# A change to a kernel

A Trainium2 kernel in raw Bass. Each change is traced through the code before it is run; then its result is given, and at the end why.

## The inputs

From the reference program:

~~~python
kernel_name = 'mk_flamingo_gated_d2_seqx_r4_d2bd43'
~~~

The reference program's inputs, by name, type and shape:

~~~text
x: float32 [128, 128, 256]
ctx_1024: float32 [128, 128, 256]
mask_BxSxS2_ik1: int32 [128, 128, 128]
g_xattn: float32 [2]
g_ffn: float32 [2]
L0_ffn_kernel: bfloat16 [256, 256]
L0_ffn_input_scale: float32 [1]
L0_ffn_kernel_scale: float32 [1]
L0_ffn_bias: bfloat16 [256]
L1_xattn_Wq: float32 [256, 256]
L1_xattn_bq: float32 [256]
L1_xattn_Wk: float32 [256, 256]
L1_xattn_bk: float32 [256]
L1_xattn_Wv: float32 [256, 256]
L1_xattn_bv: float32 [256]
L1_xattn_Wo: float32 [256, 256]
L1_xattn_bo: float32 [256]
L1_ffn_weight: float32 [256, 256]
L1_ffn_gamma: float32 [256]
L1_ffn_beta: float32 [256]
~~~

## The kernel

This version passes the check below. Parts that the changes do not touch are left out, as marked.

~~~python
from contextlib import ExitStack
import concourse.bass as bass
from concourse import mybir
FP32 = mybir.dt.float32
BF16 = mybir.dt.bfloat16
I32 = mybir.dt.int32
U32 = mybir.dt.uint32
ALU = mybir.AluOpType
ACT = mybir.ActivationFunctionType
AX = mybir.AxisListType
P = 128
D = 256
H = 16
DH = D // H
G = 4
HG = H // G
DC = D // P
VW = DH + 1
RING = 4
UNROLL = 2 * RING
EPS = 1e-5
SCALE = float(DH) ** -0.5
MASKED = -float(2 ** 100)
ROUND = 1.5 * 2.0 ** 23
F8_ROUND = 1.5 * 2.0 ** 20
F8_LEAST = 2.0 ** -6
F8_MOST = 448.0
F8_UP = 9.0 / 8.0 * 2.0 ** 119
# ... lines 29 to 32 left out
def build(nc, x, ctx, mask, g_xattn, g_ffn, f8_kernel, in_scale, kernel_scale, f8_bias,
          wq, bq, wk, bk, wv, bv, wo, bo, w_tern, gamma, beta, out):
    NB = x.shape[0]
# ... lines 36 to 42 left out
    with stack:
        def sb(name, shape, dt):
            return stack.enter_context(nc.sbuf_tensor(name, shape, dt))
# ... lines 46 to 49 left out
        X = sb("X", [P, NB * D], FP32)
        identf = sb("identf", [P, P], FP32)
        ident = sb("ident", [P, P], BF16)
        gate = sb("gate", [P, 4], FP32)
        scales = sb("scales", [P, 4], FP32)
        inv_sk = sb("inv_sk", [P, 1], FP32)
        f8_bias_bc = sb("f8_bias_bc", [P, D], BF16)
# ... lines 57 to 67 left out
        shift4 = sb("shift4", [P, NB], FP32)
        rstd4 = sb("rstd4", [P, NB], FP32)
        absmax = sb("absmax", [P, NB], FP32)
        U = [sb(f"U{n}", [P, 4, P], FP32)[:, :, :] for n in range(RING)]
        UM = [sb(f"UM{n}", [P, 4, 2, P], FP32)[:, :, :, :] for n in range(RING)]
        a_probs = [sb(f"probs{n}", [P, H // 2, P], FP32)[:, :, :] for n in range(2)]
        spare = sb("spare", [P, 4 * D], FP32)
        a_e = spare[:, 2 * D:4 * D]
        xn_T = sb("xn_T", [P, DC, 2, P], FP32)[:, :, :, :]
        xn_flat = xn_T.rearrange("p c b t -> p (c b t)")
        A_T_LAST = (NB - 14) // 2
# ... lines 79 to 84 left out
        V = [sb(f"V{n}", [P, H, VW], FP32) for n in range(RING)]
# ... lines 86 to 90 left out
        attn_T = sb("attn_T", [P, G, P], FP32)
# ... lines 92 to 94 left out
        nmax = sb("nmax", [P, H], FP32)
        rden = sb("rden", [P, H], FP32)
        attn = sb("attn", [P, D], FP32)
        ff_xy = sb("ff_xy", [P, 2, D], BF16)
        a_y = [sb(f"ff_y{n}", [P, 2, D], BF16)[:, :, :] for n in range(2)]
# ... lines 100 to 105 stand in the diff
        mask_b = [sb(f"mask_b{n}", [P, P], BF16)[:, :] for n in range(RING)]
        heads_eo = sb("heads_eo", [P, 2], FP32)
        a_stat = sb("a_stat", [P, 2, 4, 2], FP32)
        a_rstd = sb("a_rstd", [P, 2, 4], FP32)
        a_shift = sb("a_shift", [P, 2, 4], FP32)
        a_var = sb("a_var", [P, 4], FP32)
        zero_col = sb("zero_col", [P, 1], FP32)
        a_nmax = sb("a_nmax", [P, 2, H], FP32)
# ... lines 114 to 119 left out
        c_x = [a_probs[n // 2][:, n % 2 * HG:(n % 2 + 1) * HG, :].rearrange("p h t -> p (h t)") for n in range(RING)]
# ... lines 121 to 124 left out
        max_pair = ps("bank_max", [P, 2, HG, P], FP32)
        exp_pair = ps("bank_exp", [P, 2, HG, P], FP32)
        bank_max = [max_pair[:, n, :, :] for n in range(2)]
        bank_exp = [exp_pair[:, n, :, :] for n in range(2)]
        bank_t = [ps(f"bank_t{n}", [P, 512], FP32) for n in range(2)]
        bank_o = ps("bank_o", [P, 512], FP32)
        bank_m = ps("bank_m", [P, 512], FP32)
        bank_tb = [b[:, :].bitcast(BF16) for b in bank_t]
        bank_y = [b.rearrange("p h t -> p (h t)") for b in bank_max + bank_exp]
        bank_x = [b[:, :] for b in (*bank_t, bank_o, bank_m)]
# ... lines 135 to 137 left out
        bv_cols = attn_T[:, 0:DC, :]
# ... lines 139 to 169 left out
        a_v_made = sem("a_v_made")
# ... lines 171 to 174 left out
        a_probs_made = sem("a_probs_made")
        a_attn_made = sem("a_attn_made")
        a_attn_out = sem("a_attn_out")
        a_attn_back = sem("a_attn_back")
        a_attn_normed = sem("a_attn_normed")
        a_x_added = sem("a_x_added")
        a_fx_made = sem("a_fx_made")
        a_ff_scaled = sem("a_ff_scaled")
        a_grid_made = sem("a_grid_made")
        a_grid_added = sem("a_grid_added")
        a_fq_made = sem("a_fq_made")
        a_fq_Td = sem("a_fq_Td")
        a_fq_out = sem("a_fq_out")
        a_fy_made = sem("a_fy_made")
        a_y_out = sem("a_y_out")
        a_y_used = sem("a_y_used")
# ... lines 191 to 225 left out
        c_normed_v = sem("c_normed_v")
        c_normed_p = sem("c_normed_p")
        c_Td = sem("c_Td")
        c_out = sem("c_out")
        c_q_made = sem("c_q_made")
# ... lines 231 to 237 stand in the diff
        B_LO, B_HI = -7, NB + 8
        def step_of(run, i):
            run(i, i % UNROLL, lambda off: 0 <= i + off < NB)
        def both_passes(run_a, run_b, settle=lambda: None):
            for i in range(A_LO, A_ALONE):
                step_of(run_a, i)
                if i < 13:
                    settle()
            for i in range(A_ALONE, A_HI):
                step_of(run_a, i)
                settle()
                step_of(run_b, i - AB)
                settle()
            for i in range(B_ALONE, B_HI):
                step_of(run_b, i)
                if i < 9 or i >= NB - 8:
                    settle()
        def steps_c(run, lo, hi):
            for i in range(lo, hi):
                run(i, i % RING, lambda off: 0 <= i + off < NB // 2)
        def xs(b):
            return X[:, b * D:(b + 1) * D]
        def xs2(b):
            return X[:, b * D:(b + 2) * D]
# ... lines 262 to 266 left out
        def ctx_landed(b, again):
            return ctx_in[b % RING], 16 * (again * NB // RING + b // RING + 1)
        def sh_T_landed(b, again):
            return sh_T_in[b % 2], 16 * (again * NB // 2 + b // 2 + 1)
# ... lines 271 to 274 left out
        def upto(n):
            return min(max(n, 0), NB)
# ... lines 277 to 283 left out
        def _(sp):
            for tile, src in ((gate[:, 0:2], rows(g_xattn)), (gate[:, 2:4], rows(g_ffn)),
                              (scales[:, 0:1], rows(in_scale)), (scales[:, 1:2], rows(kernel_scale)),
                              (f8_bias_bc[:, :], rows(f8_bias)),
# ... lines 288 to 295 left out
                sp.dma_start(tile, src).then_inc(consts_in, 16)
            for n, w in enumerate((wq, wk, wv, wo, w_tern)):
                sp.dma_start(X[:, (NB - 10 + 2 * n) * D:(NB - 8 + 2 * n) * D].rearrange("p (c n) -> p c n", c=DC),
                             w.rearrange("(c p) n -> p c n", p=P)).then_inc(weights_in, 16)
            def step_a(i, k, live):
                if i == 13:
                    sp.wait_ge(tern_made, 1)
                if live(3):
                    if live(-1):
                        sp.wait_ge(a_v_made, i)
                    sp.dma_start(a_ctx[(k + 3) % RING], ctx_d[:, i + 3, :]).then_inc(ctx_in[(k + 3) % RING], 16)
                if live(7):
                    sp.dma_start(xs(i + 7), x_d[:, i + 7, :]).then_inc(x_in[(k + 7) % UNROLL], 16)
                if live(0):
# ... lines 310 to 315 stand in the diff
            def step_b(i, k, live):
                if live(4):
                    if i < 0:
                        sp.wait_ge(a_v_made, NB + i + 1)
                        sp.wait_ge(*ctx_T_landed(NB + i))
                    else:
                        sp.wait_ge(b_v_proj, i + 1)
                    sp.dma_start(a_ctx[k % RING], out_d[:, i + 4, :]).then_inc(ctx_in[k % RING], 16)
                if live(3):
                    if live(1):
                        sp.wait_ge(b_mask_made, i + 2)
                    sp.dma_start(mask_i[(k + 1) % 2], mask_d[:, i + 3, :]).then_inc(mask_in[(k + 1) % 2], 16)
                if live(0):
                    sp.wait_ge(b_mask_made, i + 1)
                    if live(-2):
                        sp.wait_ge(b_exp_seeded, 2 * i - 2)
                    sp.dma_start(mask_T[k % 2], mask_b[k % RING], transpose=True).then_inc(mask_T_in[k % 2], 16)
                    sp.wait_ge(b_shift_made, i + 1)
                    if live(-2):
# ... lines 335 to 344 stand in the diff
                sp.wait_ge(c_x_done, i + 1)
                sp.dma_start(out_d[:, 2 * i:2 * i + 2, :], x_view[:, 2 * i:2 * i + 2, :]).then_inc(stored[i % RING], 16)
            for n in range(RING):
                sp.wait_ge(stored[n], 16 * (NB // 2 // RING))
        @block.gpsimd
        def _(pool):
            own = [0]
            def mine(ins):
                own[0] += 1
                ins.then_inc(pool_own, 1)
            def settle():
                pool.wait_ge(pool_own, own[0])
            mine(nc.gpsimd.memset(ident[:, :], 0.0))
            mine(nc.gpsimd.memset(identf[:, :], 0.0))
            settle()
            for m in (ident, identf):
# ... lines 361 to 376 left out
            def step_a(i, k, live):
                odd = k % 2 == 1
                if odd and (live(3) or live(-5)):
# ... lines 380 to 382 left out
                    mine(nc.gpsimd.tensor_tensor(a_var[:, lo:hi], a_stat[:, s, lo:hi, 1],
                                                 eps_col[:, 0:1].broadcast_to([P, hi - lo]), ALU.add))
                    nc.gpsimd.tensor_tensor(a_shift[:, s, lo:hi], zero_col[:, 0:1].broadcast_to([P, hi - lo]),
                                            a_stat[:, s, lo:hi, 0], ALU.subtract).then_inc(a_stats_got, 1)
                    settle()
                    mine(nc.gpsimd.tensor_tensor(a_rstd[:, s, lo:hi], a_var[:, lo:hi],
                                                 eps_col[:, 1:2].broadcast_to([P, hi - lo]), ALU.pow))
                    settle()
                    nc.gpsimd.tensor_tensor(a_shift[:, s, lo:hi], a_shift[:, s, lo:hi], a_rstd[:, s, lo:hi], ALU.mult)\
                      .then_inc(a_norm, 1)
                if live(1):
                    s = (k + 1) % RING
                    pool.wait_ge(a_in_out, i + 2)
                    mine(nc.gpsimd.tensor_scalar(UM[s][:, :, 0, :], U[s][:, :, :], heads_eo[:, 0:1], 0.0,
# ... lines 397 to 405 stand in the diff
                if live(0):
                    if live(-1):
# ... lines 408 to 413 stand in the diff
                    nc.gpsimd.tensor_tensor(grid_of, grid_of, a_e, ALU.add).then_inc(a_grid_added, 1)
            def step_b(i, k, live):
                odd = k % 2 == 1
                s = k // 2 % 2
                if odd and (live(5) or live(-7)):
                    lo, hi = 0 if live(-7) else 2, 4 if live(5) else 2
                    pool.wait_ge(b_stats, b_stats_by(i - 1))
                    mine(nc.gpsimd.tensor_tensor(a_var[:, lo:hi], a_stat[:, s, lo:hi, 1],
                                                 eps_col[:, 0:1].broadcast_to([P, hi - lo]), ALU.add))
                    nc.gpsimd.tensor_tensor(a_shift[:, s, lo:hi], zero_col[:, 0:1].broadcast_to([P, hi - lo]),
                                            a_stat[:, s, lo:hi, 0], ALU.subtract).then_inc(b_stats_got, 1)
                    settle()
                    mine(nc.gpsimd.tensor_tensor(a_rstd[:, s, lo:hi], a_var[:, lo:hi],
                                                 eps_col[:, 1:2].broadcast_to([P, hi - lo]), ALU.pow))
                    settle()
                    if live(-7):
                        mine(nc.gpsimd.tensor_tensor(rstd4[:, i - 7:i - 5], a_rstd[:, s, 0:2],
                                                     zero_col[:, 0:1].broadcast_to([P, 2]), ALU.add))
                        nc.gpsimd.tensor_tensor(shift4[:, i - 7:i - 5], a_shift[:, s, 0:2], a_rstd[:, s, 0:2],
                                                ALU.mult).then_inc(b_n2_ready, 1)
                    if live(5):
                        nc.gpsimd.tensor_tensor(a_shift[:, s, 2:4], a_shift[:, s, 2:4], a_rstd[:, s, 2:4], ALU.mult)\
                          .then_inc(b_n1_made, 1)
                if live(1):
                    if odd:
                        pool.wait_ge(b_qk_made, i + 3)
                    mine(nc.gpsimd.tensor_scalar(k_eo[(k + 1) % 2][:, :, 0, :], kT[(k + 1) % UNROLL], heads_eo[:, 0:1],
                                                 0.0, ALU.mult, ALU.add))
                    nc.gpsimd.tensor_scalar(k_eo[(k + 1) % 2][:, :, 1, :], kT[(k + 1) % UNROLL], heads_eo[:, 1:2], 0.0,
                                            ALU.mult, ALU.add).then_inc(b_masked, 1)
                if live(0):
                    for e in range(2):
                        mine(nc.gpsimd.tensor_scalar(q_eo[k % RING][:, :, e, :], qT[k % RING], heads_eo[:, e:e + 1], 0.0,
                                                     ALU.mult, ALU.add))
                    mine(nc.gpsimd.tensor_tensor(xs(i), xs(i), bo_bc[:, :], ALU.add))
                if live(-7):
                    pool.wait_ge(b_n2_made, i - 6)
                    mine(nc.gpsimd.tensor_tensor(n2[k % 2], n2[k % 2], gamma_bc[:, :], ALU.mult))
                    settle()
                    nc.gpsimd.tensor_tensor(n2[k % 2], n2[k % 2], beta_bc[:, :], ALU.add).then_inc(b_n2_scaled, 1)
                if live(0):
                    if live(-1):
                        pool.wait_ge(*sh_T_landed(i - 1, 1))
                    else:
                        pool.wait_ge(*sh_T_landed(NB - 1, 0))
                    pool.wait_ge(b_max_made, i + 1)
                    top_of_shift(k % 2).then_inc(b_shift_made, 1)
            both_passes(step_a, step_b, settle)
            pool.drain().then_inc(pass_end, 1)
            pool.wait_ge(pass_end, 5)
            def step_c(i, k, live):
                if live(3):
                    if live(-1):
                        pool.wait_ge(c_Td, i)
                    for n in range(2):
                        b = 2 * i + 6 + n
                        nc.gpsimd.tensor_scalar(c_x[(k + 3) % RING][:, n * D:(n + 1) * D], xs(b), col(rstd4, b),
                                                col(shift4, b), ALU.mult, ALU.add).then_inc(c_normed_p, 1)
            steps_c(step_c, 0, NB // 2)
        @block.scalar
        def _(act):
            act.wait_ge(consts_in, 16 * CONSTS)
            nc.scalar.activation(gate[:, :], gate[:, :], ACT.Tanh).then_inc(gates_made, 1)
            for n in range(4):
                act.wait_ge(set_w_T, n + 1)
                nc.scalar.activation(wT[n][:, :, :].rearrange("p c n -> p (c n)"), bank_t[n % 2][:, :], ACT.Copy)\
                  .then_inc(set_w_out, 1)
            act.wait_ge(set_w_T, 5)
            nc.scalar.activation(tern[:, :, :].rearrange("p c n -> p (c n)"), bank_t[0][:, :], ACT.Copy)\
              .then_inc(tern_made, 1)
            def attn_copy():
                return nc.scalar.activation(attn_T[:, :, :].rearrange("p g t -> p (g t)"), bank_o[:, :], ACT.Copy)
            def exp_of(n):
                return nc.scalar.activation(a_probs[n], exp_pair[:, :, :, :].rearrange("p i h t -> p (i h) t"), ACT.Exp,
                                            scale=SCALE)
            def normed(dst, b, s, n):
                return nc.scalar.activation(dst, xs(b), ACT.Identity, bias=a_shift[:, s, n:n + 1],
                                            scale=a_rstd[:, s, n:n + 1])
            def step_a(i, k, live):
                odd = k % 2 == 1
                if odd and live(2):
                    normed(a_xn[1], i + 2, (k // 2 + 1) % 2, 3).then_inc(a_xn_made, 1)
                if not odd and live(-5):
                    normed(ff_xy[:, 1, :], i - 5, (k + 7) // 2 % 2, 1).then_inc(a_fx_made, 1)
                if live(-2):
                    act.wait_ge(a_scores, 2 * (i - 2) + 1)
                    exp_of(1).then_inc(a_probs_made, 1)
                if live(1):
                    if live(-3):
                        act.wait_ge(*ctx_T_landed(i - 3))
# ... lines 504 to 515 stand in the diff
                        act.wait_ge(a_fq_made, p)
                    elif p >= 2:
                        act.wait_ge(a_fq_made, p - 1)
                    act.wait_ge(a_fx_made, p + 1)
                    nc.scalar.activation(a_t(p), ff_xy[:, :, :].rearrange("p b n -> p (b n)"), ACT.Copy,
                                         scale=scales[:, 2:3]).then_inc(a_ff_scaled, 1)
# ... lines 522 to 527 stand in the diff
                    if live(-7):
                        act.wait_ge(a_ff_scaled, (i - 7) // 2 + 1)
# ... lines 530 to 542 stand in the diff
                                            ACT.Copy)
            def step_b(i, k, live):
                odd = k % 2 == 1
                if live(5) and not live(4):
                    act.wait_ge(b_primed, 1)
# ... lines 548 to 553 left out
                if not odd and live(4):
# ... lines 555 to 557 left out
                if live(-7):
                    if odd:
# ... lines 560 to 562 left out
                    nc.scalar.activation(n2[k % 2], xs(i - 7), ACT.Identity, bias=col(shift4, i - 7),
                                         scale=col(rstd4, i - 7)).then_inc(b_n2_made, 1)
# ... lines 565 to 567 left out
                if live(-3):
                    act.wait_ge(b_cn_Td, i - 2)
                    nc.scalar.activation(cn_nT.rearrange("p c t -> p (c t)"), bank_t[1][:, D:2 * D], ACT.Copy)\
                      .then_inc(b_cn_out, 1)
                if live(1):
                    act.wait_ge(b_v_proj, i + 2)
                    nc.scalar.activation(V[(k + 1) % RING][:, :, 0:DH],
                                         bank_m[:, 0:D].rearrange("p (h d) -> p h d", d=DH), ACT.Copy)\
# ... lines 576 to 581 left out
                if live(4):
                    act.wait_ge(b_in_Td, i + 5)
                    nc.scalar.activation(xn_T[:, :, k % 2, :], bank_t[0][:, 0:D].rearrange("p (c t) -> p c t", c=DC),
                                         ACT.Copy).then_inc(b_in_out, 1)
                if live(-2):
                    act.wait_ge(b_attn_made, i - 1)
                    attn_copy().then_inc(b_attn_out, 1)
            both_passes(step_a, step_b)
            act.drain().then_inc(pass_end, 1)
            act.wait_ge(pass_end, 5)
            def step_c(i, k, live):
                if live(0):
                    act.wait_ge(c_Td, i + 1)
                    for c in range(DC):
                        last = nc.scalar.activation(c_f[k][:, c, :, :],
                                                    bank_x[k].rearrange("p (b c t) -> p c b t", b=2, c=DC)[:, c],
                                                    ACT.Identity, bias=gb_T[:, 1, c:c + 1], scale=gb_T[:, 0, c:c + 1])
                    last.then_inc(c_out, 1)
                if i < 0:
                    nc.scalar.activation(c_x[(k + 3) % RING][:, 0:D], xs(2 * i + 6), ACT.Identity,
                                         bias=col(shift4, 2 * i + 6), scale=col(rstd4, 2 * i + 6))\
                      .then_inc(c_normed, 1)
            steps_c(step_c, -3, NB // 2)
        @block.vector
        def _(vec):
            own = [0]
            def mine(ins):
                own[0] += 1
                ins.then_inc(vec_own, 1)
                return own[0]
# ... lines 612 to 618 stand in the diff
                return a_stats_done[0]
            def edge():
                settle()
                vec.wait_ge(a_stats, a_stats_done[0])
                if b_stats_done[0]:
                    vec.wait_ge(b_stats, b_stats_done[0])
            def b_stat_of(ins):
                b_stats_done[0] += 1
                ins.then_inc(b_stats, 1)
                return b_stats_done[0]
            mine(v.memset(ones, 1.0))
            mine(v.memset(a_stat[:, :, :, :], 1.0))
            mine(v.memset(bank_o[:, :], 0.0))
            vec.wait_ge(consts_in, 16 * CONSTS)
            v.tensor_copy(bv_cols, bv_T[:, :].rearrange("p (c o) -> p c o", o=1).broadcast_to([P, DC, P]))\
             .then_inc(bv_made, 1)
            mine(v.reciprocal(scales[:, 2:3], scales[:, 0:1]))
            mine(v.reciprocal(inv_sk[:, :], scales[:, 1:2]))
            mine(v.tensor_tensor(scales[:, 3:4], scales[:, 0:1], scales[:, 1:2], ALU.mult))
            settle()
            mine(v.tensor_scalar(scales[:, 3:4], scales[:, 3:4], 1.0 / (F8_UP * F8_DOWN), None, ALU.mult))
            vec.wait_ge(ident_made, 2)
            eo = identf[:, :].rearrange("p (a e d) -> p a e d", e=2, d=DH)
            for e in range(2):
                mine(v.tensor_reduce(heads_eo[:, e:e + 1], eo[:, :, e, :], axis=AX.XY, op=ALU.max))
            def round_f8(dst, t, e):
                mine(v.tensor_scalar(e.bitcast(U32), t.bitcast(U32), EXPONENT, None, ALU.bitwise_and))
                settle()
                mine(v.tensor_scalar(e, e, F8_LEAST, F8_ROUND, ALU.max, ALU.mult))
                settle()
                mine(v.tensor_tensor(t, t, e, ALU.add))
                settle()
                return v.tensor_tensor(dst, t, e, ALU.subtract)
            for c in range(DC):
                mine(v.tensor_scalar(ff_t[:, :], f8_w[:, c, :], inv_sk[:, :], None, ALU.mult))
                settle()
                mine(round_f8(attn[:, :], ff_t[:, :], ff_e[:, :]))
                settle()
                mine(v.scalar_tensor_tensor(ff_e[:, :], attn[:, :], -1.0, attn[:, :], ALU.mult, ALU.max))
# ... lines 658 to 660 left out
                mine(v.reciprocal(ff_t[:, :], ff_e[:, :]))
                mine(v.tensor_scalar(attn[:, :], attn[:, :], F8_DOWN, None, ALU.mult))
                settle()
                mine(v.scalar_tensor_tensor(f8_w[:, c, :], ff_t[:, :], 0.0, attn[:, :], ALU.mult, ALU.add))
                settle()
            vec.wait_ge(weights_in, 16 * 5)
            wt = X[:, (NB - 2) * D:NB * D]
            absw = scratch2[:, 2 * D:4 * D]
            mine(v.scalar_tensor_tensor(absw, wt, -1.0, wt, ALU.mult, ALU.max))
# ... lines 670 to 672 left out
            mine(v.tensor_scalar(nmax[:, 1:2], bank_m[:, 0:1], 1.0 / (D * D), THRESHOLD, ALU.mult, ALU.mult))
            settle()
            mine(v.tensor_scalar(nmax[:, 2:3], nmax[:, 1:2], -1.0, None, ALU.mult))
# ... lines 676 to 679 left out
            mine(v.tensor_tensor(kept, absw, kept, ALU.mult))
# ... lines 681 to 687 left out
            mine(v.tensor_scalar(nmax[:, 5:6], bank_m[:, 1:2], 1.0, None, ALU.max))
            settle()
            mine(v.reciprocal(nmax[:, 6:7], nmax[:, 5:6]))
            settle()
            mine(v.tensor_tensor(alpha[:, :], bank_m[:, 2:3], nmax[:, 6:7], ALU.mult))
            vec.wait_ge(gates_made, 1)
            vec.wait_ge(bv_out, 1)
            mine(v.tensor_tensor(bo_bc[:, :], max_pair[:, 0, 0:2, :].rearrange("p h t -> p (h t)"), bo_bc[:, :], ALU.add))
            settle()
            mine(v.tensor_scalar(bo_bc[:, :], bo_bc[:, :], gate[:, 1:2], None, ALU.mult))
# ... lines 698 to 705 stand in the diff
                return v.tensor_reduce(a_nmax[:, k2, n * H // 2:(n + 1) * H // 2],
                                       max_pair[:, :, :, :].rearrange("p i h t -> p (i h) t"), axis=AX.X,
                                       op=ALU.max, negate=True)
# ... lines 709 to 760 stand in the diff
            def max_seed(ring):
                return v.tensor_copy(max_pair[:, :, :, :].rearrange("p i h t -> p (i h) t"),
                                     mask_b[ring].rearrange("p (o t) -> p o t", o=1).broadcast_to([P, H // 2, P]))
            def step_b(i, k, live):
                odd = k % 2 == 1
# ... lines 766 to 768 left out
                if live(-4):
                    vec.wait_ge(b_y_made, i - 3)
                    v.scalar_tensor_tensor(xs(i - 4), bank_m[:, D:2 * D], gate[:, 1:2], xs(i - 4),
                                           ALU.mult, ALU.add).then_inc(b_y_added, 1)
                if live(-5):
                    vec.wait_ge(b_y_added, i - 4)
                    n_f = b_stat_of(v.bn_stats(st6_b[n][:, 6:12], xs(i - 5)))
                if live(7):
                    n_bn = b_stat_of(v.bn_stats(st6_b[n][:, 0:6], xs(i + 7)))
# ... lines 778 to 782 left out
                if live(-3):
                    vec.wait_ge(b_attn_back, i - 2)
                    mine(v.reciprocal(rden[:, :], bank_oh[:, :, DH]))
                    settle()
                    attn_scaled().then_inc(b_attn_normed, 1)
                if live(1):
                    vec.wait_ge(*mask_landed(i + 1))
                    v.tensor_scalar(mask_b[(k + 1) % RING], mask_i[(k + 1) % 2], 0.0, MASKED,
                                    ALU.is_equal, ALU.mult).then_inc(b_mask_made, 1)
                def biased(pair, part):
                    return v.tensor_tensor(pair.rearrange("p c b t -> p c (b t)"),
                                           bank_t[0][:, :].rearrange("p (c n) -> p c n", c=DC),
                                           bqk_T[:, part * DC:(part + 1) * DC].rearrange("p (c o) -> p c o", o=1)
                                           .broadcast_to([P, DC, 2 * P]), ALU.add)
                if odd and live(1) or not odd and live(2):
                    vec.wait_ge(b_qk_proj, i + 3)
                    (biased(k_pair[(k + 1) // 2 % RING], 1) if odd else biased(q_pair[(k + 2) // 2 % 2], 0))\
                        .then_inc(b_qk_made, 1)
                if odd and (live(7) or live(-5)) and (live(3) or live(-9)) and not live(0):
# ... lines 802 to 821 left out
            vec.wait_ge(b_n2_used, NB)
            mine(v.tensor_reduce(nmax[:, 0:1], absmax[:, :], axis=AX.X, op=ALU.max))
            settle()
            v.tensor_copy(spread, nmax[:, 0:1].broadcast_to([P, P])).then_inc(scale_in, 1)
            vec.wait_ge(scale_all, 1)
            mine(v.tensor_reduce(nmax[:, 1:2], bank_t[0][:, 0:P], axis=AX.X, op=ALU.max))
            settle()
            mine(v.tensor_scalar(nmax[:, 2:3], nmax[:, 1:2], 1e-8, 1.0 / QMAX, ALU.max, ALU.mult))
            settle()
            mine(v.reciprocal(nmax[:, 3:4], nmax[:, 2:3]))
            mine(v.tensor_tensor(nmax[:, 4:5], nmax[:, 2:3], alpha[:, :], ALU.mult))
            settle()
            mine(v.tensor_scalar(rstd4[:, :], rstd4[:, :], nmax[:, 3:4], None, ALU.mult))
            mine(v.tensor_scalar(shift4[:, :], shift4[:, :], nmax[:, 3:4], None, ALU.mult))
            mine(v.tensor_scalar(gb_T[:, 1, :], gb_T[:, 1, :], nmax[:, 3:4], None, ALU.mult))
# ... lines 837 to 839 left out
            def step_c(i, k, live):
                if live(0):
                    vec.wait_ge(c_out, i + 1)
                    v.tensor_scalar(c_qT[k].rearrange("p c b t -> p (c b t)"), c_f[k].rearrange("p c b t -> p (c b t)"),
                                    ROUND, ROUND, ALU.add, ALU.subtract).then_inc(c_q_made, 1)
                if live(-1):
                    vec.wait_ge(c_y_made, i)
                    v.scalar_tensor_tensor(xs2(2 * i - 2), bank_y[(k + 3) % RING],
                                           nmax[:, 4:5], xs2(2 * i - 2), ALU.mult, ALU.add).then_inc(c_x_done, 1)
                if i < 0:
                    v.tensor_scalar(c_x[(k + 3) % RING][:, D:2 * D], xs(2 * i + 7), col(rstd4, 2 * i + 7),
                                    col(shift4, 2 * i + 7), ALU.mult, ALU.add).then_inc(c_normed_v, 1)
            steps_c(step_c, -3, NB // 2 + 1)
        @block.tensor
        def _(pe):
# ... lines 855 to 857 left out
            def weight_T(n):
                w = X[:, (NB - 10 + 2 * n) * D:(NB - 8 + 2 * n) * D]
                for ic in range(DC):
                    for oc in range(DC):
                        last = nc.tensor.transpose(
                            bank_t[n % 2][:, (ic * DC + oc) * P:(ic * DC + oc + 1) * P],
                            w[:, oc * D + ic * P:oc * D + (ic + 1) * P], identf[:, :])
# ... lines 865 to 870 left out
            mm(bank_m[:, 0:1], ones, nmax[:, 0:1], start=True, stop=True).then_inc(tern_tot, 1)
            pe.wait_ge(tern_sum, 2)
            mm(bank_m[:, 1:3], ones, nmax[:, 3:5], start=True, stop=True).then_inc(tern_tot, 1)
            pe.wait_ge(set_w_out, 4)
            weight_T(4)
            pe.wait_ge(bv_made, 1)
            for c in range(DC):
                last = mm(max_pair[:, 0, 0:2, :].rearrange("p h t -> p (h t)"), bv_cols[:, c, :], woT[:, c, :],
# ... lines 879 to 889 stand in the diff
                    if r == 3 and masked:
                        pe.wait_ge(a_masked, masked)
                    last = mm(exp_pair[:, r % 2, :, :], ones_b[32 * r:32 * r + 32, :],
                              sh_T[ring][32 * r:32 * r + 32, :], start=start, stop=False, skip_group_check=True)
# ... lines 894 to 900 left out
            def weigh(k4, n, c, j):
                r, e = 2 * n + j // 2, j % 2
                return mm(bank_o[32 * j:32 * j + VW, (2 * c + n) * P:(2 * c + n + 1) * P],
                          V[k4][:, 8 * c + 2 * r + e, :], a_probs[n][:, r % 2 * HG + 2 * c + e, :],
                          start=True, stop=True)
            def fill_a(i, n, k, live):
                now = (U[k % RING][:, 0:DC], UM[k % RING][:, DC:2 * DC])
                before = (U[(k + 2) % RING][:, DC:2 * DC], UM[(k + 2) % RING][:, 0:DC])
                lo, hi = 2 * n, 2 * (1 - n)
                if live(-2):
                    if n == 1:
# ... lines 912 to 917 stand in the diff
                for c in range(DC):
                    if live(0):
                        if c == 0 and n + 2 * i > 0:
                            pe.wait_ge(a_max_made, 2 * i + n)
                        max_mm(lo, c, now, True)
                        last = max_mm(lo + 1, c, now, True)
                        if c == DC - 1:
                            last.then_inc(a_max_scores, 1)
                    if live(-2):
                        exp_mm(hi, c, before)
                        last = exp_mm(hi + 1, c, before)
                        if c == DC - 1:
                            last.then_inc(a_scores, 1)
# ... lines 931 to 939 stand in the diff
                    for n in range(DC):
                        nc.tensor.transpose(bank_t[0][:, n * P:(n + 1) * P], a_xn[(k + 1) % 2][:, n * P:(n + 1) * P],
                                            identf[:, :])
                    pe.wait_ge(*ctx_landed(i + 1, 0))
                    for n in range(DC):
# ... lines 945 to 950 stand in the diff
                        for c in range(DC):
# ... lines 952 to 979 stand in the diff
                lo, hi = 2 * n, 2 * (1 - n)
                for c in range(DC):
                    if live(0):
                        if c == 0:
# ... lines 984 to 993 left out
                if live(-2):
                    if n == 0:
                        pe.wait_ge(*sh_T_landed(i - 2, 1))
                    add_shift(n, k % 2, False).then_inc(b_scores, 1)
# ... lines 998 to 1003 stand in the diff
                    last.then_inc(b_primed, 1)
                if live(0) and not live(-3):
                    pe.wait_ge(b_masked, i + 1)
                if live(-2) and not live(2):
                    pe.wait_ge(b_shift_made, i - 1)
                fill_b(i, 0, k, live)
                if live(-3):
                    pe.wait_ge(b_attn_out, i - 2)
                    attn_transposes(i + 1 if odd and live(1) else None).then_inc(b_attn_back, 1)
                elif odd and live(1):
# ... lines 1014 to 1017 left out
                def project_pair(w, src):
                    for n in range(DC):
                        for c in range(DC):
                            if n == 1 and c == 0 and live(-1):
                                pe.wait_ge(b_shift_made, i)
                            last = mm(bank_t[0][:, n * D:(n + 1) * D].rearrange("p (b t) -> p b t", b=2),
                                      w[:, c, n * P:(n + 1) * P], src(c), start=c == 0, stop=c == DC - 1)
                    last.then_inc(b_qk_proj, 1)
                if odd and live(1):
                    project_pair(wkT, lambda c: ctx_pair[(k + 1) // 2 % 2][:, :, c, :])
                elif not odd and live(2):
                    project_pair(wqT, lambda c: xn_T[:, c, :, :])
                fill_b(i, 1, k, live)
                if live(-3):
                    pe.wait_ge(b_attn_normed, i - 2)
                    for c in range(DC):
                        if c == 1 and live(4):
                            pe.wait_ge(b_xn_made, i + 5)
                        last = nc.tensor.transpose(bank_t[1][:, D + c * P:D + (c + 1) * P], attn[:, c * P:(c + 1) * P],
                                                   identf[:, :])
                    last.then_inc(b_cn_Td, 1)
                if odd and live(1) or not odd and live(2):
                    pe.wait_ge(b_qk_made, i + 3)
                if live(4):
                    if not live(-3):
                        pe.wait_ge(b_xn_made, i + 5)
                    for c in range(DC):
                        last = nc.tensor.transpose(bank_t[0][:, c * P:(c + 1) * P], a_xn[k % 2][:, c * P:(c + 1) * P],
                                                   identf[:, :])
# ... lines 1047 to 1049 left out
                if live(1) and not live(-2) and (k + AB) % 2 == 1:
                    pe.wait_ge(a_y_out, (i + AB - 9) // 2 + 1)
                if live(1):
                    for c in range(DC):
                        last = mm(bank_m[:, 0:D], ctx_T[(k + 1) % RING][:, c, :], wvT[:, c, :],
                                  start=c == 0, stop=c == DC - 1)
                    last.then_inc(b_v_proj, 1)
                if live(-2):
                    for c in range(DC):
                        for j in range(HG):
# ... lines 1060 to 1079 left out
            nc.tensor.transpose(bank_t[0][:, 0:P], spread, identf[:, :]).then_inc(scale_all, 1)
# ... lines 1081 to 1121 left out
~~~

## The check

Each version is built for the chip and then run in the instruction-level simulator with its race detector on. The run must end, and the outputs must be finite and agree with the reference within bounds. A version can fail by a data race, a semaphore race, a deadlock, NaN or inf, wrong values, a read of memory that it has not written, or a refusal by the build. The simulator fills memory that was never written with NaN and refuses most reads of bytes that still belong to an earlier tile.

## Change 1, to the kernel above

~~~diff
--- before.py
+++ after.py
@@ -100,6 +100,7 @@
         n2 = [t.rearrange("p b n -> p (b n)").bitcast(FP32) for t in a_y]
         ff_t, ff_e = n2
         ff_qq = sb("ff_qq", [P, 2, D], BF16)
+        ff_qT = sb("ff_qT", [P, 2 * DC, P], BF16)
         ff_qT2 = sb("ff_qT2", [P, 2 * DC, P], BF16)
         cn_nT = ff_xy[:, :, :].rearrange("p c n -> p (c n)").bitcast(FP32).rearrange("p (c t) -> p c t", c=DC)
         mask_i = [sb(f"mask_i{n}", [P, P], I32)[:, :] for n in range(2)]
@@ -231,7 +232,7 @@
         c_y_made = sem("c_y_made")
         c_x_done = sem("c_x_done")
         stored = [sem(f"stored{n}") for n in range(RING)]
-        A_LO, A_HI = -7, NB + 9
+        A_LO, A_HI = -7, NB + 11
         A_ALONE = NB - 1
         AB = A_ALONE + 7
         B_ALONE = A_HI - AB
@@ -310,6 +311,13 @@
                     sp.wait_ge(a_in_out, i + 1)
                     sp.dma_start(out_d[:, i, :], U[k % RING][:, DC:2 * DC, :].rearrange("p c t -> p (c t)"))\
                       .then_inc(ctx_T_out[k % RING], 16)
+                if k % 2 == 0 and live(-8):
+                    sp.wait_ge(a_fq_made, (i - 8) // 2 + 1)
+                    if live(-10):
+                        sp.wait_ge(a_fq_out, (i - 10) // 2 + 1)
+                    sp.dma_start(ff_qT[:, :, :], ff_qq[:, :, :].rearrange("p b n -> p (b n)"), transpose=True)\
+                      .then_inc(a_fq_Td, 16)
+                if live(0):
                     sp.wait_ge(a_shift_made, i + 1)
                     sp.dma_start(sh_T[k % 2].rearrange("p (b t) -> p b t", b=4), sh, transpose=True)\
                       .then_inc(sh_T_in[k % 2], 16)
@@ -335,10 +343,7 @@
                         sp.wait_ge(b_scores, 2 * i - 2)
                     sp.dma_start(sh_T[k % 2].rearrange("p (b t) -> p b t", b=4), sh, transpose=True)\
                       .then_inc(sh_T_in[k % 2], 16)
-            for i in range(A_LO, A_HI):
-                step_of(step_a, i)
-            for i in range(B_LO, B_HI):
-                step_of(step_b, i)
+            both_passes(step_a, step_b)
             sp.drain().then_inc(pass_end, 1)
             sp.wait_ge(pass_end, 5)
             for i in range(NB // 2):
@@ -397,9 +402,6 @@
                                                  ALU.mult, ALU.add))
                     nc.gpsimd.tensor_scalar(UM[s][:, :, 1, :], U[s][:, :, :], heads_eo[:, 1:2], 0.0,
                                             ALU.mult, ALU.add).then_inc(a_masked, 1)
-                if live(-3):
-                    pool.wait_ge(a_attn_normed, i - 2)
-                    nc.gpsimd.tensor_tensor(xs(i - 3), xs(i - 3), attn[:, :], ALU.add).then_inc(a_x_added, 1)
                 if live(1):
                     nc.gpsimd.tensor_scalar(V[s][:, :, 0:DH], a_ctx[s].rearrange("p (h d) -> p h d", d=DH),
                                             gate[:, 0:1], 0.0, ALU.mult, ALU.add).then_inc(a_v_made, 1)
@@ -408,6 +410,9 @@
                         pool.wait_ge(*sh_T_landed(i - 1, 0))
                     pool.wait_ge(a_max_made, 2 * i + 2)
                     top_of_shift(k % 2).then_inc(a_shift_made, 1)
+                if live(-3):
+                    pool.wait_ge(a_attn_normed, i - 2)
+                    nc.gpsimd.tensor_tensor(xs(i - 3), xs(i - 3), attn[:, :], ALU.add).then_inc(a_x_added, 1)
                 if odd and live(-7):
                     pool.wait_ge(a_grid_made, (i - 7) // 2 + 1)
                     grid_of = a_t((i - 7) // 2)
@@ -504,12 +509,16 @@
                     act.wait_ge(a_in_Td, i + 2)
                     nc.scalar.activation(U[(k + 1) % RING][:, :, :].rearrange("p c t -> p (c t)"), bank_t[0][:, :],
                                          ACT.Copy).then_inc(a_in_out, 1)
+                if live(-3):
+                    act.wait_ge(a_attn_made, i - 2)
+                    attn_copy().then_inc(a_attn_out, 1)
                 if odd and live(-9):
-                    if live(-13):
-                        act.wait_ge(a_y_used, (i - 13) // 2 + 1)
-                    act.wait_ge(a_fy_made, (i - 9) // 2 + 1)
-                    nc.scalar.activation(a_y[(k + 7) // 2 % 2].rearrange("p b n -> p (b n)"), bank_m[:, :],
-                                         ACT.Copy, scale=scales[:, 3:4]).then_inc(a_y_out, 1)
+                    act.wait_ge(a_fq_Td, 16 * ((i - 9) // 2 + 1))
+                    if live(-11):
+                        act.wait_ge(a_fy_made, (i - 11) // 2 + 1)
+                    nc.scalar.activation(ff_qT2[:, :, :].rearrange("p c t -> p (c t)"),
+                                         ff_qT[:, :, :].rearrange("p c t -> p (c t)"),
+                                         ACT.Copy, scale=F8_UP).then_inc(a_fq_out, 1)
                 if not odd and live(-6):
                     p = (i - 6) // 2
                     if p > A_T_LAST:
@@ -522,6 +531,12 @@
                 if live(-2):
                     act.wait_ge(a_scores, 2 * (i - 2) + 2)
                     exp_of(0).then_inc(a_probs_made, 1)
+                if odd and live(-9):
+                    if live(-13):
+                        act.wait_ge(a_y_used, (i - 13) // 2 + 1)
+                    act.wait_ge(a_fy_made, (i - 9) // 2 + 1)
+                    nc.scalar.activation(a_y[(k + 7) // 2 % 2].rearrange("p b n -> p (b n)"), bank_m[:, :],
+                                         ACT.Copy, scale=scales[:, 3:4]).then_inc(a_y_out, 1)
                 if odd and (live(3) or live(-5)):
                     act.wait_ge(a_norm, (i + 3) // 2 + 1)
                 if odd and live(-5):
@@ -530,13 +545,6 @@
                     normed(ff_xy[:, 0, :], i - 5, k // 2 % 2, 0)
                 if not odd and live(2):
                     normed(a_xn[0], i + 2, (k // 2 + 1) % 2, 2).then_inc(a_xn_made, 1)
-                if not odd and live(-8):
-                    act.wait_ge(a_fq_Td, (i - 8) // 2 + 1)
-                    nc.scalar.activation(ff_qT2[:, :, :].rearrange("p c t -> p (c t)"), bank_tb[1][:, 4 * P:8 * P],
-                                         ACT.Copy, scale=F8_UP).then_inc(a_fq_out, 1)
-                if live(-2):
-                    act.wait_ge(a_attn_made, i - 1)
-                    attn_copy().then_inc(a_attn_out, 1)
             def exp_seed(ring):
                 return nc.scalar.activation(exp_pair[:, :, :, :].rearrange("p i h t -> p (i h) t"),
                                             mask_T[ring].rearrange("p (o t) -> p o t", o=1).broadcast_to([P, H // 2, P]),
@@ -612,7 +620,7 @@
             def settle(n=None):
                 vec.wait_ge(vec_own, own[0] if n is None else n)
             v = nc.vector
-            a_stats_done, b_stats_done = [0], [0]
+            a_stats_done, b_stats_done, n_y = [0], [0], [0]
             def a_stat_of(ins):
                 a_stats_done[0] += 1
                 ins.then_inc(a_stats, 1)
@@ -698,8 +706,9 @@
             settle()
             v.tensor_tensor(alpha[:, :], alpha[:, :], gate[:, 3:4], ALU.mult).then_inc(setup_done, 1)
             bank_oh = bank_o[:, :].rearrange("p (h c) -> p h c", h=H)
-            def attn_scaled():
-                return v.tensor_tensor(attn[:, :].rearrange("p (h d) -> p h d", d=DH), bank_oh[:, :, 0:DH],
+            bank_ah = bank_t[1][:, :].rearrange("p (h c) -> p h c", h=H)
+            def attn_scaled(bank=bank_oh):
+                return v.tensor_tensor(attn[:, :].rearrange("p (h d) -> p h d", d=DH), bank[:, :, 0:DH],
                                        rden[:, :].rearrange("p (h o) -> p h o", o=1).broadcast_to([P, H, DH]),
                                        ALU.mult)
             def max_of(n, k2):
@@ -709,52 +718,51 @@
             def step_a(i, k, live):
                 odd = k % 2 == 1
                 s, n = (k + 1) // 2 % 2, (k + 1) % 2
-                y = a_y[(k + 6) // 2 % 2]
+                y = a_y[(k + 5) // 2 % 2]
                 if live(0):
                     vec.wait_ge(a_max_scores, 2 * i + 1)
                     max_of(0, k % 2).then_inc(a_max_made, 1)
-                if live(-3):
-                    vec.wait_ge(a_attn_back, i - 2)
-                    n_rden = mine(v.reciprocal(rden[:, :], bank_oh[:, :, DH]))
                 if live(5):
                     vec.wait_ge(*x_landed(i + 5))
                     n_bn = a_stat_of(v.bn_stats(st6[:, :], xs(i + 5)))
-                if live(-3):
-                    settle(n_rden)
-                    attn_scaled().then_inc(a_attn_normed, 1)
                 if odd and (live(5) or live(-3)) and (live(1) or live(-7)) and not live(0):
                     vec.wait_ge(a_stats_got, (i + 1) // 2 + 1)
                 if live(5):
                     vec.wait_ge(a_stats, n_bn)
                     a_stat_of(v.bn_aggr(a_stat[:, s, 2 + n, :], st6[:, :]))
                 if not odd and live(-8):
-                    if live(-10) and not live(0):
-                        vec.wait_ge(a_fq_Td, (i - 10) // 2 + 1)
+                    if live(-10):
+                        vec.wait_ge(a_fq_Td, 16 * ((i - 10) // 2 + 1))
                     vec.wait_ge(a_grid_added, (i - 8) // 2 + 1)
                     v.tensor_tensor(ff_qq[:, :, :].rearrange("p b n -> p (b n)"), a_t((i - 8) // 2), a_e,
                                     ALU.subtract)\
                      .then_inc(a_fq_made, 1)
+                if odd and live(-11):
+                    vec.wait_ge(a_y_out, (i - 11) // 2 + 1)
+                    n_y[0] = mine(v.tensor_tensor(y, y, f8_bias_bc[:, :].rearrange("p (b n) -> p b n", b=1)
+                                                  .broadcast_to([P, 2, D]), ALU.add))
                 if live(0):
                     vec.wait_ge(a_max_scores, 2 * i + 2)
                     max_of(1, k % 2).then_inc(a_max_made, 1)
+                if live(-3):
+                    vec.wait_ge(a_attn_back, i - 2)
+                    n_rden = mine(v.reciprocal(rden[:, :], bank_ah[:, :, DH]))
+                    settle(n_rden)
+                    attn_scaled(bank_ah).then_inc(a_attn_normed, 1)
                 if odd and live(-7):
                     vec.wait_ge(a_ff_scaled, (i - 7) // 2 + 1)
                     n_e = mine(v.tensor_scalar(a_e.bitcast(U32), a_t((i - 7) // 2).bitcast(U32), EXPONENT, None,
                                                ALU.bitwise_and))
-                if not odd and live(-10):
-                    vec.wait_ge(a_y_out, (i - 10) // 2 + 1)
-                    n_y = mine(v.tensor_tensor(y, y, f8_bias_bc[:, :].rearrange("p (b n) -> p b n", b=1)
-                                               .broadcast_to([P, 2, D]), ALU.add))
+                if odd and live(-7):
+                    settle(n_e)
+                    v.tensor_scalar(a_e, a_e, F8_LEAST, F8_ROUND, ALU.max, ALU.mult).then_inc(a_grid_made, 1)
+                if not odd and live(-12):
+                    settle(n_y[0])
+                    v.scalar_tensor_tensor(xs2(i - 12), y.rearrange("p b n -> p (b n)"), gate[:, 2:3],
+                                           xs2(i - 12), ALU.mult, ALU.add).then_inc(a_y_used, 1)
                 if live(-3):
                     vec.wait_ge(a_x_added, i - 2)
                     n_bn = a_stat_of(v.bn_stats(st6f[:, :], xs(i - 3)))
-                if odd and live(-7):
-                    settle(n_e)
-                    v.tensor_scalar(a_e, a_e, F8_LEAST, F8_ROUND, ALU.max, ALU.mult).then_inc(a_grid_made, 1)
-                if not odd and live(-10):
-                    settle(n_y)
-                    v.scalar_tensor_tensor(xs2(i - 10), y.rearrange("p b n -> p (b n)"), gate[:, 2:3],
-                                           xs2(i - 10), ALU.mult, ALU.add).then_inc(a_y_used, 1)
                 if live(-3):
                     vec.wait_ge(a_stats, n_bn)
                     a_stat_of(v.bn_aggr(a_stat[:, s, n, :], st6f[:, :]))
@@ -879,11 +887,11 @@
                           start=c == 0, stop=c == DC - 1)
             last.then_inc(bv_out, 1)
             pe.wait_ge(setup_done, 1)
-            def attn_transposes(ctx_of=None):
+            def attn_transposes(ctx_of=None, to=bank_o):
                 for g in range(G):
                     if ctx_of is not None and g >= 2:
                         pe.wait_ge(*ctx_landed(ctx_of + g - 2, 1))
-                    last = nc.tensor.transpose(bank_o[:, g * P:(g + 1) * P], attn_T[:, g, :], identf[:, :])
+                    last = nc.tensor.transpose(to[:, g * P:(g + 1) * P], attn_T[:, g, :], identf[:, :])
                 return last
             def add_shift(n, ring, start, masked=0):
                 for r in (2 * (1 - n), 2 * (1 - n) + 1):
@@ -912,6 +920,8 @@
                         pe.wait_ge(a_probs_made, 2 * (i - 2) + 1)
                     else:
                         pe.wait_ge(*sh_T_landed(i - 2, 0))
+                    if n == 0 and live(-3):
+                        pe.wait_ge(a_probs_made, 2 * (i - 3) + 2)
                     add_shift(n, k % 2, True, i + 1 if live(0) and n == 0 else 0)
                 elif live(0):
                     pe.wait_ge(a_masked, i + 1)
@@ -931,9 +941,6 @@
             def step_a(i, k, live):
                 odd = k % 2 == 1
                 fill_a(i, 0, k, live)
-                if live(-3):
-                    pe.wait_ge(a_attn_out, i - 2)
-                    attn_transposes().then_inc(a_attn_back, 1)
                 if live(1):
                     s = (k + 1) % RING
                     pe.wait_ge(a_xn_made, i + 2)
@@ -945,6 +952,26 @@
                         last = nc.tensor.transpose(bank_t[0][:, (DC + n) * P:(DC + n + 1) * P],
                                                    a_ctx[s][:, n * P:(n + 1) * P], identf[:, :])
                     last.then_inc(a_in_Td, 1)
+                if live(-3):
+                    pe.wait_ge(a_probs_made, 2 * (i - 3) + 2)
+                    for c in range(DC):
+                        for j in range(HG):
+                            last = weigh((k + 1) % RING, 0, c, j)
+                    last.then_inc(a_attn_made, 1)
+                fill_a(i, 1, k, live)
+                if live(-3):
+                    pe.wait_ge(a_attn_out, i - 2)
+                    if live(-4):
+                        pe.wait_ge(a_attn_normed, i - 3)
+                    attn_transposes(to=bank_t[1]).then_inc(a_attn_back, 1)
+                if live(-2):
+                    for c in range(DC):
+                        for j in range(HG):
+                            if c == 0 and j == 0:
+                                pe.wait_ge(a_probs_made, 2 * (i - 2) + 1)
+                            if c == 0 and j == 1:
+                                pe.wait_ge(a_v_made, i - 1)
+                            weigh((k + 2) % RING, 1, c, j)
                 if odd and live(-9):
                     pe.wait_ge(a_fq_out, (i - 9) // 2 + 1)
                     for b in range(2):
@@ -952,28 +979,6 @@
                             last = mm(bank_m[:, b * D:(b + 1) * D], ff_qT2[:, DC * b + c, :], f8_w[:, c, :],
                                       start=c == 0, stop=c == DC - 1)
                     last.then_inc(a_fy_made, 1)
-                fill_a(i, 1, k, live)
-                if live(-2):
-                    if live(-3):
-                        pe.wait_ge(a_attn_normed, i - 2)
-                    if not live(0):
-                        pe.wait_ge(a_v_made, i - 1)
-                if live(-2):
-                    for c in range(DC):
-                        for j in range(HG):
-                            weigh((k + 2) % RING, 1, c, j)
-                if not odd and live(-8):
-                    pe.wait_ge(a_fq_made, (i - 8) // 2 + 1)
-                    for n in range(2 * DC):
-                        last = nc.tensor.transpose(bank_tb[1][:, (4 + n) * P:(5 + n) * P],
-                                                   ff_qq[:, n // DC, n % DC * P:(n % DC + 1) * P], ident[:, :])
-                    last.then_inc(a_fq_Td, 1)
-                if live(-2):
-                    pe.wait_ge(a_probs_made, 2 * (i - 2) + 2)
-                    for c in range(DC):
-                        for j in range(HG):
-                            last = weigh((k + 2) % RING, 0, c, j)
-                    last.then_inc(a_attn_made, 1)
             def fill_b(i, n, k, live):
                 now = (qT[k % RING], k_eo[k % 2])
                 before = (kT[(k + 6) % UNROLL], q_eo[(k + 2) % RING])
@@ -998,6 +1003,7 @@
             def step_b(i, k, live):
                 odd = k % 2 == 1
                 if live(5) and not live(4):
+                    pe.wait_ge(a_probs_made, 2 * NB)
                     for b in bank_max + bank_exp:
                         last = mm(b, ident[:, :], ident[:, :].rearrange("p (o t) -> p o t", o=1)
                                   .broadcast_to([P, HG, P]), start=True, stop=True, skip_group_check=True)
~~~

### Trace

1. Hunks in order.
   - A new SBUF tensor `ff_qT`, 2*DC*P*2 = 1024 bytes per partition.
   - `A_HI` goes from NB+9 to NB+11, so `B_ALONE` = NB+11-(NB+6) = 5.
   - SP: at even i with `live(-8)`, a DMA transpose `ff_qq` -> `ff_qT`, `a_fq_Td` by 16; its loops become `both_passes`.
   - Pool: the `a_attn_normed` wait and the add into `xs(i - 3)` move from before the V write to after `top_of_shift`.
   - ACT: `attn_copy` moves to after `a_in_out` for batch i-3; `a_fq_out` reads `ff_qT` at odd i, `live(-9)`; `a_y_out` moves after `exp_of(0)`.
   - DVE: `attn_scaled` reads `bank_t[1]`; bias add at `live(-11)`, use at `live(-12)`.
   - PE: the n=0 weigh moves one step later (batch i-3), between the input transposes and `fill_a(i, 1)`; attention transposes go to `bank_t[1]`; new `a_probs_made` waits; quantised transposes are removed; priming waits `2 * NB`.

2. `ff_qT` and the transpose. One writer, SP, after `a_fq_made` (i-8)//2+1; the reader waits `a_fq_Td` 16*((i-9)//2+1). For pair 0 the DMA is at i=8 and ACT at i=9 waits 16. Overwriting at i=10 waits `a_fq_out` 1, from ACT at i=9. DVE rewrites `ff_qq` at i=10 after `a_fq_Td` 16. The operand is bf16, 128 partitions, issued from SP into SBUF, which the Trainium skill's DMA page allows. All printed DMA transposes are on SP, so there is one transposing stream. These closures rest on completed counts.

3. Trip counts. For pair p: `a_fy_made` at i=2p+9, `a_y_out` at 2p+9, bias at 2p+11, use at 2p+12. The last pair, p=NB/2-1, is used at NB+10, the last i below A_HI. The slots: ACT `(k + 7) // 2 % 2` at 2p+9 gives p%2; DVE `(k + 5) // 2 % 2` gives p%2 at both 2p+11 and 2p+12. The rewrite of that slot waits `a_y_used` for pair p-2. The schedule is complete.

4. Can the new order lock? At step i, SP waits `a_fq_made` before sending sh_T. DVE reaches it after `max_of(0)`, which needs only `fill_a(i, 0)`, fed by sh_T of i-2. `a_grid_added` comes from Pool at i-1, whose `a_attn_normed` wait needs PE step i-1 only. PE's `a_attn_out` wait needs ACT's copy, which follows `a_attn_made` issued earlier by PE. No cycle appears in these lines.

5. Probabilities. `fill_a(i, 0)` may now overwrite `exp_pair` only after `pe.wait_ge(a_probs_made, 2 * (i - 3) + 2)`, so `exp_of(0)` of batch i-3 has read it. `exp_of(0)` in ACT step i overwrites `a_probs[0]` after `a_scores` 2*(i-2)+2, signalled by `fill_a(i, 1)`, which PE issues after `weigh((k + 1) % RING, 0, c, j)`; matmuls complete in program order per the Trainium skill's TensorE page. Closed.

6. Does `weigh((k + 2) % RING, 1, c, j)` read V too soon, its `a_v_made` wait sitting at j == 1? The j == 0 matmul reads V of batch i-2 first. PE has already passed `sh_T_landed(i - 2, 0)` in `fill_a(i, 0)`, which follows Pool's shift of step i-2. That batch's V was written in Pool step i-3. Each Q7 core is strict FIFO, so completion of the later shift covers the earlier V write. Ordered.

7. Now the reverse direction: may Pool overwrite V while PE still reads it? Pool step i, `live(1)`, has s=(k+1)%4 and writes `V[s][:, :, 0:DH]` for batch i+1. That slot previously held batch i-3. PE's moved weigh for batch i-3 reads `V[(k + 1) % RING]`, the same tensor, in the same step i.

8. What used to order this? `pool.wait_ge(a_attn_normed, i - 2)` stood just before the V write, and it implied that batch i-3 was weighed, transposed and scaled. Moreover, the n=0 weigh of batch i-3 formerly ended in PE step i-1. Both protections are altered: the read is a step later and the wait is below the write.

9. What remains ahead of the V write in Pool step i? `pool.wait_ge(a_in_out, i + 2)`, then the two UM instructions, then V. `a_in_out` comes from ACT after `a_in_Td` i+2. PE signals `a_in_Td` and only afterwards issues the n=0 weigh. ACT's own wait for `a_attn_made` i-2 is after `a_in_out`, so it adds nothing.

10. Waits left from Pool step i-1: `a_max_made` 2i and `a_attn_normed` i-3, the latter covering batch i-4. Neither reaches batch i-3. At odd i a statistics wait begins the step, and its lines are left out; at even i that block is skipped altogether.

11. With i=4: Pool waits `a_in_out` 6, makes UM[1], then writes V[1] for batch 5. PE in step 4 signals `a_in_Td` 6, waits `a_probs_made` 4, and then weighs batch 1 with `V[1]`. Nothing orders those matmul reads before the Pool write. For a middle trip, i=20, batch 21 goes over batch 17 in V[1] with the same gap. The last is batch NB-1, at i=NB-2, where PE still weighs NB-5. The two accesses to V are unordered on every even step from 4 up to there. Usually the two UM instructions delay the write, but that is timing, with no semaphore behind it.

12. Remaining places. `bank_t[1]`: PE's new transposes wait `a_attn_normed` i-3 before overwriting what DVE read. `bank_o`: the next n=1 weigh follows `a_attn_out` i-2. `ff_qT2` waits `a_fy_made` of the previous pair. In step b, `bank_t[1]` is first written for attention at i=NB+9, past the last use in pass A at NB+2. No other fault found among printed lines.

13. Weighing: the V overwrite against PE's late n=0 weigh is unordered from early steps, before the feed-forward pipeline begins. A happens-before detector should flag it even if the timing happens to be benign. The forecast is a data race on `V`.

Verdict before the run: it fails with a data race (chance of passing: 6 in 100).

### Result

The version failed with a data race.

~~~text
RaceCondition: Single-core race (core 0)
WRITE(V0) without proper synchronization with prior op READ(V0) which is PE instruction #99, but this WRITE is only synchronized with PE instructions through #98.
Prior Instruction I-19334 :  PE Matmult wait:S[a_probs_made]>=2 out=[dt.float32@bank_o_set:[[512, 17], [1, 128]]] in=[dt.float32@probs0_set:[[1024, 128], [1, 128]], dt.float32@V0_set:[[272, 128], [1, 17]]] start_tensor_calc=True stop_tensor_calc=True tile_size=(128, 32) tile_position=(0, 0) 
Current Instruction I-2664 :  PL TensorScalarPtr out=[dt.float32@V0_set:[[272, 128], [17, 16], [1, 16]]] in=[dt.float32@ctx0_set:[[512, 128], [1, 256]], dt.float32@gate_set:[[4, 128], [1, 1]], 0] op0=AluOpType.mult reverse0=False op1=AluOpType.add reverse1=False apply_transpose=False is_tensor_scalar_addr=False is_scalar_tensor_tensor=False is_tensor_tensor_scan=False negate_second_output=False  update:S[a_v_made]++1
~~~

## Trying a fix

Steps 7 to 9 found this fault. `a_probs_made>=2` on PE #99 marks batch 0's n=0 weigh at i=3; Pool's write puts batch 4 into V0, covered only through #98. Step 10's unprinted odd-step wait did not help. A wait on `a_attn_made` belongs before the write.

~~~diff
--- before.py
+++ after.py
@@ -404,4 +404,6 @@
                                             ALU.mult, ALU.add).then_inc(a_masked, 1)
                 if live(1):
+                    if live(-3):
+                        pool.wait_ge(a_attn_made, i - 2)
                     nc.gpsimd.tensor_scalar(V[s][:, :, 0:DH], a_ctx[s].rearrange("p (h d) -> p h d", d=DH),
                                             gate[:, 0:1], 0.0, ALU.mult, ALU.add).then_inc(a_v_made, 1)
~~~

Count i-2 of `a_attn_made` follows the last n=0 weigh of batch i-3, and its n=1 weigh is earlier in PE order, so both reads precede the V write. PE reaches that signal without anything from Pool step i, so no cycle appears. No space is added. The remaining risk is a second fault in the reordered attention or feed-forward stages, or in unprinted lines, that this early race hid. Chance of passing: 82 in 100.

The patched version passed the check.

The pass confirms that the `a_attn_made` wait removes the race and that no deadlock follows; the patched version was not run on a chip. The patch cures the fault and keeps the whole change. It gives up the overlap of Pool's V write with the n=0 weigh. Restoring the `a_attn_normed` wait above the V write would order it too, but later.

## Why change 1 failed

The rule is the Trainium skill's, in its architecture overview: the engines run in parallel, and only semaphores order them. Before the change, `pool.wait_ge(a_attn_normed, i - 2)` stood ahead of the V write, and the n=0 weigh of batch i-3 ran in PE step i-1. On a chip the write could land before the weigh reads V, so the result could be wrong there too (not run).

The trace in hindsight. The forecast of the trace was right. Steps 7 to 10 decided it. The list in step 10 of the waits from Pool step i-1 is not complete: among others, it leaves out `sh_T_landed(i - 2, 0)`, where i-1 is odd the statistics wait, and, where i-1 is odd and has `live(-7)`, the wait on `a_grid_made`. None of the waits left out covers the n=0 weigh of batch i-3, so the finding stands. Step 11 confined its finding to even steps from i=4, because the statistics wait at odd steps stands partly in left-out lines; the message shows the race already at i=3, so that wait did not order it. Step 6 rests partly on the unprinted body of `top_of_shift`. The patched version keeps the placements cleared in steps 2 to 6 and 12, and they passed in the simulator; that settles nothing about a chip.

To carry over. When a change delays a read of a ring slot on one engine or moves a wait past the write that refills the slot on another, list the waits still ahead of that write and check that one is signalled at or after the slot's last read.
